# A change to a kernel

A Trainium2 kernel in raw Bass. Each change is traced through the code before it is run; then its result is given, and at the end why.

## The inputs

From the reference program:

~~~python
kernel_name = 'mk_vit_tower_d1_tok_img256_r4_304ad4'
~~~

The reference program's inputs, by name, type and shape:

~~~text
x: float32 [4, 64, 64, 64]
L0_tok_conv1_w: float32 [16, 64]
L0_tok_conv1_b: float32 [16]
L0_tok_bn_gamma: float32 [16]
L0_tok_bn_beta: float32 [16]
L0_tok_bn_mean: float32 [16]
L0_tok_bn_var: float32 [16]
L0_tok_conv2_w: float32 [9, 16]
L0_tok_conv2_b: float32 [9]
L0_attn_Wq: float32 [64, 64]
L0_attn_bq: float32 [64]
L0_attn_Wk: float32 [64, 64]
L0_attn_bk: float32 [64]
L0_attn_Wv: float32 [64, 64]
L0_attn_bv: float32 [64]
L0_ffn_router_w: float32 [32, 64]
L0_ffn_router_b: float32 [32]
L0_ffn_W1: float32 [32, 64, 16]
L0_ffn_b1: float32 [32, 16]
L0_ffn_W2: float32 [32, 16, 64]
L0_ffn_b2: float32 [32, 64]
~~~

## The kernel

This version passes the check below. Parts that the changes do not touch are left out, as marked.

~~~python
import numpy as np
import concourse.bass as bass
from concourse import mybir
from contextlib import ExitStack
F32 = mybir.dt.float32
F32R = mybir.dt.float32r
I32 = mybir.dt.int32
ALU = mybir.AluOpType
ACT = mybir.ActivationFunctionType
AX_X = mybir.AxisListType.X
ds = bass.ds
B, C, IMG, W = 4, 64, 64, 64
O, TAPS = 16, 9
D = W
HH = 2
TILES = IMG // HH
S = TILES * 128
QB = 1024
BT = QB // 128
NQ = S // QB
BLOCKS = B * NQ
PAIRS = TILES // 2
E, H = 32, 16
FT = E * H // 128
RING = 8
GRING = NQ + 1
SCALE = float(D) ** -0.5
EPS = 1e-5
BIG = 2.0 ** 100
RSQRT_SEED = float(0x5F3759DF)
SAFE_SCORE = 60.0
NORM_LIMIT = 2 * SAFE_SCORE ** 2 / (SCALE ** 2 * (D + 1))
ONCE = dict(w2c=TAPS * 128, wqm=128, wqb=128, wkm=128, wkb=128,
            w1m=E * H, w1b=E * H, mask=E * H, rm=E, rb=E, wvm=130, wvb=130)
KEPT = dict(w1c=128, bn=5, b2c=TAPS, ident=128, w2=FT * D, b2=D, desc=E, e0=128)
def columns(parts):
    at, out = 0, {}
    for name, n in parts.items():
        out[name] = (at, at + n)
        at += n
    return out, at
ONCE_AT, ONCE_N = columns(ONCE)
KEPT_AT, KEPT_N = columns(KEPT)
TAPS_OF = " ".join(f"tap{t}" for t in range(TAPS))
NBANK = 3
TWO = ("g", "nm", "hid")
def at(i, names):
    return [f"{n}@{i}" for n in names.split()]
def opening_groups():
    return {
        -1: [*at(0, "c1 " + TAPS_OF), *at(1, "c1 tap0 tap1"), *at(0, "xt"), *at(1, "tap2"), *at(0, "g"),
             *at(1, "tap3"), *at(0, "nm")],
        0: at(1, "tap4 tap5"),
        1: at(1, "tap6"),
        2: [*at(1, "tap7 tap8"), *at(2, "c1 tap0 tap1")],
        3: at(1, "xt"),
        4: at(2, "tap2 tap3 tap4 tap5"),
        5: [*at(1, "g"), *at(2, "tap6 tap7")],
        6: [*at(2, "tap8"), *at(3, "c1 tap0 tap1")],
        7: [*at(1, "nm"), *at(2, "xt")],
        8: at(3, "tap2 tap3 tap4"),
        9: [*at(2, "g"), *at(3, "tap5 tap6 tap7 tap8")],
        11: [*at(2, "nm"), *at(3, "xt")],
        12: at(3, "g"),
        13: at(3, "nm"),
    }
def second_groups():
    m, i, j = 0, 4, 5
    return {
        1: [*at(i, "c1"), *at(m, "pz0 pz1")],
        2: at(i, "tap0"),
        3: at(i, "tap1 tap2"),
        4: [*at(i, "tap3"), *at(m, "yt"), *at(i, "tap4 tap5")],
        5: at(i, "tap6 tap7"),
        6: [*at(m, "lg"), *at(i, "tap8")],
        7: at(j, "c1"),
        8: [*at(j, "tap0"), *at(m, "ot"), *at(j, "tap1")],
        9: [*at(m, "hid0"), *at(i, "xt"), *at(j, "tap2")],
        10: [*at(m, "hid1"), *at(j, "tap3")],
        11: [*at(i, "g"), *at(j, "tap4")],
        12: [*at(m, "hid2"), *at(i, "nm"), *at(j, "tap5")],
        13: [*at(m, "hid3"), *at(j, "tap6 tap7")],
        14: [*at(j, "tap8"), *at(m, "o2")],
        16: [*at(m, "fin"), *at(j, "xt g nm")],
    }
def usual_groups(n):
    m, i = n - 1, n + NQ
    groups = {
        1: [*at(i, "c1"), *at(m, "pz0 pz1")],
        2: at(i, "tap0"),
        3: at(i, "tap1 tap2"),
        4: at(m, "yt"),
        5: at(i, "tap3 tap4 tap5"),
        6: [*at(i, "tap6"), *at(m, "lg")],
        7: at(i, "tap7 tap8"),
        8: at(m, "ot"),
        9: at(m, "hid0"),
        10: [*at(m, "hid1"), *at(i, "xt")],
        11: at(i, "g"),
        12: at(m, "hid2"),
        13: [*at(m, "hid3"), *at(i, "nm")],
        14: at(m, "o2"),
        16: at(m, "fin"),
    }
    if i < BLOCKS:
        return groups
    return {g: [f for f in names if f.endswith(f"@{m}")] for g, names in groups.items()}
def whole_plan():
    return [opening_groups(), second_groups(), *(usual_groups(n) for n in range(2, BLOCKS + 1))]
def split(fill):
    name, i = fill.split("@")
    return name, int(i)
class Banks:
    def __init__(self, plan):
        self.of, count, k = {}, [0] * NBANK, 0
        self.before_block = []
        for groups in plan:
            self.before_block.append(list(count))
            for g in sorted(groups):
                for fill in groups[g]:
                    mine = []
                    for _ in range(2 if fill.startswith(TWO) else 1):
                        mine.append((k, count[k]))
                        count[k] += 1
                        k = (k + 1) % NBANK
                    self.of[fill] = mine
    def bank(self, fill, part=0):
        return self.of[fill][part][0]
    def earlier(self, fill, part=0):
        return self.of[fill][part][1]
    def nth(self, fill, part=0):
        return self.of[fill][part][1] + 1
def vit_block_kernel(nc, x, once, kept, out):
    plan = whole_plan()
    banks_of = Banks(plan)
    with ExitStack() as ctx:
        def sb(name, shape, dt=F32):
            return ctx.enter_context(nc.sbuf_tensor(name, shape, dt))
        def sem(name):
            return ctx.enter_context(nc.semaphore(name))
# ... lines 141 to 156 left out
        onehot = sb("onehot", [128, BT, E])
        onehot_t = sb("onehot_t", [128, 512], F32R)
        hidden = sb("hidden", [128, FT, 2, 512])
        o2_sb = sb("o2_sb", [128, 512])
        out_sb = sb("out_sb", [128, 2, BT, D])
        stat = sb("stat", [128, 8, BT])
        g_square = sb("g_square", [128, 2, 512], F32R)
        ones = sb("ones", [128, 128], F32R)
        norm_max = sb("norm_max", [128, 2, 2 * NQ])
        first_scale = sb("first_scale", [128, 1])
        flag = sb("flag", [128, 1], I32)
        g_tile = sb("g_tile", [128, 2, 128])
        max4 = sb("max4", [128, 2, 4])
        neg_max = sb("neg_max", [128, TILES])
        w = sb("w", [128, KEPT_N])
# ... lines 172 to 179 left out
        wqk = sb("wqk", [64, 2, 128])
        a_w = sb("a_w", [128, 128])
# ... lines 182 to 185 left out
        load = {n: staged[:, a:z] for n, (a, z) in ONCE_AT.items()}
# ... lines 187 to 189 left out
        scores = ctx.enter_context(nc.psum_tensor("scores", [128, 2, QB], F32))
        z_ps = ctx.enter_context(nc.psum_tensor("z_ps", [128, 512], F32))
        banks = [ctx.enter_context(nc.psum_tensor(f"bank{k}", [128, 512], F32)) for k in range(NBANK)]
        kept_loaded, once_loaded, once_rest_loaded = sem("kept_loaded"), sem("once_loaded"), sem("once_rest_loaded")
        kept_first_loaded, qk_loaded = sem("kept_first_loaded"), sem("qk_loaded")
        x_first_loaded = sem("x_first_loaded")
        x_loaded = [sem("x_loaded0"), sem("x_loaded1")]
        qk_weights_ready, a_written, a_ready = sem("qk_weights_ready"), sem("a_written"), sem("a_ready")
# ... lines 198 to 200 left out
        filled = [sem(f"filled{k}") for k in range(NBANK)]
        drained = [sem(f"drained{k}") for k in range(NBANK)]
        scores_ready, probs_ready, pv_done = sem("scores_ready"), sem("probs_ready"), sem("pv_done")
        scores_ready_again, probs_ready_again = sem("scores_ready_again"), sem("probs_ready_again")
        pv_done_again = sem("pv_done_again")
        z_copied = sem("z_copied")
        conv1_low_ready = sem("conv1_low_ready")
        xn_ready, keys_ready = sem("xn_ready"), sem("keys_ready")
        y_ready, onehot_ready = sem("y_ready"), sem("onehot_ready")
        out_stored = [sem("out_stored0"), sem("out_stored1")]
        flag_ready, first_scale_ready = sem("flag_ready"), sem("first_scale_ready")
        g_tile_ready = sem("g_tile_ready")
        max_scores_ready, max_scores_read = sem("max_scores_ready"), sem("max_scores_read")
        diag_ready, shifted_ready, shifted_copied = sem("diag_ready"), sem("shifted_ready"), sem("shifted_copied")
        block = ctx.enter_context(nc.Block())
        def groups_of(n):
            return [(g, plan[n].get(g, [])) for g in range(-1, PAIRS + 1)]
        def rows_of(r):
            return slice(64 * r, 64 * r + 64)
        @block.sync
        def _(sp):
            def load_image(b, lo, hi, loaded):
                for half in range(HH):
                    r0, r1 = max(lo, 1 - half), min(hi, TILES + 2 - half)
                    i0 = half * TILES + r0 - 1
                    sp.dma_start(xin[half * C:(half + 1) * C, b % 2, r0:r1, :],
                                 x[b, :, i0:i0 + r1 - r0, :]).then_inc(loaded, 16)
            def store_block(m):
                fin = f"fin@{m}"
                sp.wait_ge(drained[banks_of.bank(fin)], banks_of.nth(fin))
                for half in range(HH):
                    rows = out.rearrange("b (c h q t) w -> b q h c (t w)", c=C, h=HH, q=NQ)
                    sp.dma_start(rows[m // NQ, m % NQ, half, :, :],
                                 out_sb[half * C:(half + 1) * C, m % 2, :, :].rearrange("c t w -> c (t w)")
                                 ).then_inc(out_stored[m % 2], 16)
            first, taps, rest_of_it = KEPT_AT["b2c"][1], ONCE_AT["w2c"][1], ONCE_AT["wkb"][1]
            sp.dma_start(w[:, 0:first], kept[:, 0:first]).then_inc(kept_first_loaded, 16)
            sp.dma_start(staged[:, 0:taps], once[:, 0:taps]).then_inc(once_loaded, 16)
            load_image(0, 0, BT + 2, x_first_loaded)
            sp.dma_start(staged[0:D, taps:rest_of_it], once[0:D, taps:rest_of_it]).then_inc(qk_loaded, 16)
            sp.dma_start(w[:, first:], kept[:, first:]).then_inc(kept_loaded, 16)
            load_image(0, BT + 2, TILES + 2, x_loaded[0])
            sp.dma_start(staged[:, rest_of_it:], once[:, rest_of_it:]).then_inc(once_rest_loaded, 16)
# ... lines 244 to 250 left out
                sp.wait_ge(out_stored[k], 32 * BLOCKS // 2)
        @block.gpsimd
        def _(pool):
            P = nc.gpsimd
            P.memset(xn_block[:, :, 0:1], 1.0)
            P.memset(y_block[:, :, 0:1], 1.0)
            P.memset(ones[:, :].bitcast(F32), 1.0)
            P.memset(norm_max[:, :, :], 0.0)
            pool.drain()
            P.engine_nop().then_inc(constants_ready, 1)
            P.memset(onehot_t[:, :].bitcast(F32), 0.0)
            P.memset(router_w[:, :], 0.0)
            P.memset(b2_w[:, :], 0.0)
            pool.drain()
            pool.wait_ge(kept_loaded, 16)
            for r in range(2):
                P.tensor_copy(b2_w[64 * r:64 * r + E, 64 * r:64 * r + D], keep["b2"][0:E, :])
                pool.drain()
            pool.wait_ge(once_rest_loaded, 16)
            P.tensor_tensor(wv_w[:, :], load["wvm"], load["wvb"], ALU.subtract)
            for r in range(2):
# ... lines 272 to 284 left out
            for i in range(BLOCKS):
                pool.wait_ge(xn_ready, i + 1)
                P.tensor_copy(keys[:, i // NQ % 2, i % NQ * BT:(i % NQ + 1) * BT, :],
                              xn_block[:, :, :]).then_inc(keys_ready, 1)
        @block.tensor
        def _(pe):
            T = nc.tensor
            def wait_free(fill, part=0):
                if banks_of.earlier(fill, part):
                    pe.wait_ge(drained[banks_of.bank(fill, part)], banks_of.earlier(fill, part))
            def wait_drained(fill, part=0):
                pe.wait_ge(drained[banks_of.bank(fill, part)], banks_of.nth(fill, part))
            def fill(full):
                name, i = split(full)
                wait_free(full)
                if full.startswith(TWO):
                    wait_free(full, 1)
                mine = banks[banks_of.bank(full)]
                done = filled[banks_of.bank(full)]
                par, q = i // NQ % 2, i % NQ
                if name == "c1":
                    if full == "c1@0":
                        pe.wait_ge(x_first_loaded, 32)
                    elif full == "c1@1":
                        pe.wait_ge(qk_weights_ready, 1)
                        T.matmul(z_ps[:, 0:128], wqk[:, 0, :], wqk[:, 1, :], start=True,
                                 stop=True).then_inc(a_written, 1)
                        pe.wait_ge(x_loaded[par], 32 * (i // NQ // 2 + 1))
                    else:
                        pe.wait_ge(x_loaded[par], 32 * (i // NQ // 2 + 1))
                    T.matmul(mine[:, :], keep["w1c"], xin[:, par, q * BT + 1:(q + 1) * BT + 1, :],
                             start=True, stop=True).then_inc(done, 1)
                elif name.startswith("tap"):
                    t = int(name[3:])
# ... lines 319 to 322 left out
                    T.matmul(mine[:, :], conv2_w[:, t * 128:(t + 1) * 128], conv1_split[:, :],
                             start=True, stop=True).then_inc(done, 1)
                elif name in ("xt", "yt"):
                    if full == "xt@0":
# ... lines 327 to 336 left out
                elif name == "g":
                    if full == "g@0":
                        pe.wait_ge(a_ready, 1)
                    wait_drained(f"xt@{i}")
                    for r in range(2):
                        T.matmul(banks[banks_of.bank(full, r)][:, :], a_w[rows_of(r), :],
                                 keys_t[rows_of(r), par, q * 512:(q + 1) * 512], start=True,
                                 stop=True).then_inc(filled[banks_of.bank(full, r)], 1)
                elif name == "nm":
                    for r in range(2):
                        wait_drained(f"g@{i}", r)
                        T.matmul(banks[banks_of.bank(full, r)][:, :], ones[:, :], g_square[:, r, :], start=True,
                                 stop=True).then_inc(filled[banks_of.bank(full, r)], 1)
                elif name.startswith("pz"):
                    if name == "pz0":
                        pe.wait_ge(z_copied, i + 1)
                    for j in range(2):
                        jj = 2 * int(name[2:]) + j
# ... lines 355 to 369 left out
                elif name.startswith("hid"):
# ... lines 371 to 376 left out
                    for r in range(2):
                        T.matmul(banks[banks_of.bank(full, r)][:, :], w1[rows_of(r), cols], y_t[rows_of(r), :],
                                 start=False, stop=True).then_inc(filled[banks_of.bank(full, r)], 1)
                elif name == "o2":
                    T.matmul(mine[:, :], b2_high[:, :], onehot_t[:, :], start=True, stop=False)
                    T.matmul(mine[:, :], b2_low[:, :], onehot_t[:, :], start=False, stop=False)
                    for f in range(FT):
                        for r in range(2):
                            wait_drained(f"hid{f}@{i}", r)
                            last = T.matmul(mine[rows_of(r), :], w2[:, f, :], hidden[:, f, r, :],
                                            start=False, stop=(f == FT - 1))
# ... lines 388 to 393 left out
            def score(n, g, c):
                for r in range(2):
                    last = T.matmul(scores[:, c, r * 512:(r + 1) * 512],
                                    keys_t[rows_of(r), n // NQ % 2, g * 128:(g + 1) * 128],
                                    g_t[rows_of(r), n % GRING, c, :], start=True, stop=True)
                return last
            def into_z(n, g):
                for r in range(2):
                    for c in range(2):
                        last = T.matmul(z_ps[rows_of(c), :], keys[:, n // NQ % 2, 2 * g + r, :],
                                        probs[:, (2 * g + c) % RING, r * 512:(r + 1) * 512],
                                        start=(g == 0 and r == 0), stop=(g == PAIRS - 1 and r == 1))
                return last
            def usual_score(n, g):
                for c in range(2):
                    unit = (n * PAIRS + g) * 2 + c
                    if unit > 1:
                        pe.wait_ge(probs_ready, unit - 1)
                    score(n, g, c).then_inc(scores_ready, 1)
            def usual_weigh(n, g):
                if g == 0 and n:
                    pe.wait_ge(z_copied, n)
                pe.wait_ge(probs_ready, (n * PAIRS + g) * 2 + 2)
                into_z(n, g).then_inc(pv_done, 1)
            def attend_again():
                into_z(0, PAIRS - 2)
                into_z(0, PAIRS - 1)
                for g in range(PAIRS):
                    for c in range(2):
                        if g or c:
                            pe.wait_ge(probs_ready_again, max(1, 2 * g + c - 1))
                        score(0, g, c).then_inc(scores_ready_again, 1)
                    if 0 < g < PAIRS - 1:
                        pe.wait_ge(probs_ready_again, 2 * g)
                        into_z(0, g - 1).then_inc(pv_done_again, 1)
                pe.wait_ge(probs_ready_again, 2 * PAIRS)
            def find_max(b):
                def tile(r):
                    for u in range(2):
                        pe.wait_ge(g_tile_ready, (r + 16 * b) * 2 + (u + 1))
                        for part in range(4):
                            if not isinstance(r, int) or b or part > 1 or u:
                                pe.wait_ge(max_scores_read, (r + 16 * b) * 8 + (4 * u + part - 1))
                            for c in range(2):
                                last = T.matmul(scores[:, part % 2, c * 512:(c + 1) * 512], g_tile[rows_of(c), u, :],
                                                keys_t[rows_of(c), b % 2, part * 512:(part + 1) * 512],
                                                start=True, stop=True)
                            last.then_inc(max_scores_ready, 1)
                def shift(q):
                    for r in range(2):
                        pe.wait_ge(diag_ready, (q + NQ * b) * 2 + (r + 1))
                        if q + b:
                            pe.wait_ge(shifted_copied, (q + NQ * b) * 2 + (r - 1))
                        T.matmul(banks[r][:, :], a_w[rows_of(r), :],
                                 keys_t[rows_of(r), b % 2, q * 512:(q + 1) * 512], start=True, stop=False)
                        T.matmul(banks[r][:, :], keep["e0"], diag[:, r, :, :].rearrange("p j n -> p (j n)"),
                                 start=False, stop=True).then_inc(shifted_ready, 1)
                for k in range(NBANK):
                    pe.wait_ge(drained[k], banks_of.before_block[max(1, NQ * b)][k])
                pe.wait_ge(probs_ready, max(2 * PAIRS * NQ * b, 2 * PAIRS))
                tile(0)
                with pe.Fori(1, TILES // 2) as r:
                    tile(r)
                for q in range(NQ):
                    shift(q)
                pe.wait_ge(max_scores_read, 128 * (b + 1))
                pe.wait_ge(shifted_copied, 8 * (b + 1))
            def shift_if_needed(b):
                pe.wait_ge(flag_ready, NQ * (b + 1))
                with pe.If(pe.value_load(flag[0:1, 0:1], min_val=0, max_val=1)):
                    find_max(b)
                    if b == 0:
                        attend_again()
                with pe.Else():
                    pe.sem_inc(max_scores_ready, 4 * TILES)
                    pe.sem_inc(shifted_ready, S // 512)
            pe.wait_ge(kept_first_loaded, 16)
            for n in range(BLOCKS + 1):
                b = n // NQ
                if n % NQ == 0 and 0 < b < B:
                    wait_drained(f"xt@{n + NQ - 1}")
                    for r in range(2):
                        wait_drained(f"g@{n + NQ - 1}", r)
                    pe.wait_ge(keys_ready, NQ * (b + 1))
                    shift_if_needed(b)
                for g, names in groups_of(n):
                    if n < BLOCKS and 0 <= g < PAIRS:
                        if n == 0 and g % (PAIRS // NQ) == 0:
                            wait_drained(f"xt@{g // (PAIRS // NQ)}")
                        if g == 0 and b == 0:
                            for r in range(2):
                                wait_drained(f"g@{n}", r)
                        usual_score(n, g)
                    if g == 0 and n:
                        for pair in (PAIRS - 2, PAIRS - 1):
                            usual_weigh(n - 1, pair)
                    for full in names:
                        fill(full)
                    if n < BLOCKS and 0 < g < PAIRS and g % 2 == 0:
# ... lines 493 to 500 left out
        def _(act):
            A = nc.scalar
            def wait_filled(full, part=0):
                act.wait_ge(filled[banks_of.bank(full, part)], banks_of.nth(full, part))
            def drain(full):
                name, i = split(full)
                mine = banks[banks_of.bank(full)]
                done = drained[banks_of.bank(full)]
                if name == "c1":
                    wait_filled(full)
                    A.activation(conv1_split[:, :], mine[:, :], ACT.Relu, bias=bn[:, 1:2], scale=bn[:, 0:1])
                    A.activation(conv1_full[64:128, :], mine[64:128, :], ACT.Relu, bias=bn[64:128, 1:2],
                                 scale=bn[64:128, 0:1]).then_inc(done, 1)
                    if full == "c1@1":
                        act.wait_ge(a_written, 1)
                        A.copy(a_w[:, :], z_ps[:, 0:128]).then_inc(a_ready, 1)
                elif name == "xt":
                    wait_filled(full)
                    A.copy(keys_t[:, i // NQ % 2, i % NQ * 512:(i % NQ + 1) * 512], mine[:, :]).then_inc(done, 1)
                elif name == "yt":
                    wait_filled(full)
                    A.copy(y_t[:, :], mine[:, :]).then_inc(done, 1)
                elif name == "g":
                    for r in range(2):
                        wait_filled(full, r)
                        k = banks_of.bank(full, r)
                        A.activation(g_square[:, r, :], banks[k][:, :], ACT.Square)
                        A.copy(g_t[:, i % GRING, r, :], banks[k][:, :]).then_inc(drained[k], 1)
                elif name == "ot":
                    wait_filled(full)
                    dst = onehot_t[:, :].rearrange("p (jj k q) -> p jj k q", jj=2, k=2)
                    src = mine[:, 0:BT // 4 * 128].rearrange("p (jj q) -> p jj q", q=128)
                    for t in range(4):
                        r0 = 64 * (t % 2)
                        last = A.copy(dst[r0:r0 + E, :, t // 2, :], src[t * E:(t + 1) * E])
                    last.then_inc(done, 1)
                elif name.startswith("hid"):
                    for r in range(2):
                        wait_filled(full, r)
                        k = banks_of.bank(full, r)
                        A.activation(hidden[:, int(name[3:]), r, :], banks[k][:, :],
                                     ACT.Relu).then_inc(drained[k], 1)
            def exponentiate(n, g, c):
                unit = (n * PAIRS + g) * 2 + c
                act.wait_ge(scores_ready, unit + 1)
                if unit >= RING:
                    act.wait_ge(pv_done, (unit - RING) // 2 + 1)
                A.activation(probs[:, unit % RING, :], scores[:, c, :], ACT.Exp,
                             scale=SCALE if n else first_scale[:, 0:1]).then_inc(probs_ready, 1)
            def exponentiate_again(g, c):
                unit = 2 * g + c
                act.wait_ge(scores_ready_again, unit + 1)
                if unit >= RING:
                    act.wait_ge(pv_done_again, (unit - RING) // 2 + 1)
                A.activation(probs[:, unit % RING, :], scores[:, c, :], ACT.Exp,
                             scale=SCALE).then_inc(probs_ready_again, 1)
            def find_max(b):
                def tile(r, t):
                    for u in range(2):
                        if t or u:
                            if not (b == 0 and t == 0 and u == 1):
                                act.wait_ge(max_scores_ready, (r + 16 * b) * 8 + (4 * u - 4))
                        A.copy(g_tile[:, u, :], tiles_of_g(b, r, u)).then_inc(g_tile_ready, 1)
                def tiles_of_g(b, r, u):
                    flat = g_t[:, :, u, :].rearrange("p k n -> p k n")
                    return flat[:, (r // (BT // 2) + NQ * b) % GRING, (r % (BT // 2)) * 128:(r % (BT // 2)) * 128 + 128]
                act.drain()
                for r in range(TILES // 2):
                    tile(r, r)
                for q in range(NQ):
                    for r in range(2):
                        act.wait_ge(shifted_ready, (q + NQ * b) * 2 + (r + 1))
                        A.copy(g_t[:, (NQ * b + q) % GRING, r, :], banks[r][:, :]).then_inc(shifted_copied, 1)
                act.drain()
            def shift_if_needed(b):
                act.wait_ge(flag_ready, NQ * (b + 1))
                with act.If(act.value_load(flag[0:1, 0:1], min_val=0, max_val=1)):
                    find_max(b)
                    if b == 0:
                        for g in range(PAIRS):
                            for c in range(2):
                                exponentiate_again(g, c)
                with act.Else():
                    act.sem_inc(g_tile_ready, TILES)
                    act.sem_inc(shifted_copied, S // 512)
            act.wait_ge(once_loaded, 16)
            A.copy(conv2_w[:, :], load["w2c"]).then_inc(weights_high_ready, 1)
            act.wait_ge(bn_ready, 1)
            for n in range(BLOCKS + 1):
                if n % NQ == 0 and 0 < n // NQ < B:
                    shift_if_needed(n // NQ)
                for g, names in groups_of(n):
                    if n < BLOCKS and 0 <= g < PAIRS:
                        if n == 0 and g == 0:
                            act.wait_ge(first_scale_ready, 1)
                        for c in range(2):
                            exponentiate(n, g, c)
# ... lines 598 to 602 left out
        def _(dve):
            V = nc.vector
            def settle():
                dve.drain()
            def wide(v, n):
                return v.unsqueeze(v.ndim).broadcast_to([*v.shape, n])
            def rsqrt(dst, v, half):
                V.tensor_scalar(half.bitcast(I32), v.bitcast(I32), 1, None, ALU.logical_shift_right)
                settle()
                V.tensor_scalar(dst.bitcast(I32), half.bitcast(I32), -1.0, RSQRT_SEED, ALU.mult, ALU.add)
                settle()
                for _ in range(3):
                    V.scalar_tensor_tensor(half, dst, -0.5, dst, ALU.mult, ALU.mult)
                    settle()
                    V.tensor_tensor(half, half, v, ALU.mult)
                    settle()
                    V.scalar_tensor_tensor(dst, half, 1.5, dst, ALU.add, ALU.mult)
                    settle()
            total, var, scratch, rstd = (stat[:, k, :] for k in range(4))
            def normalise(src):
                V.reduce_sum(total, src, AX_X)
                settle()
                V.scalar_tensor_tensor(centred[:, :, :], wide(total, D), -1.0 / D, src, ALU.mult, ALU.add)
                settle()
                V.tensor_tensor(squares[:, :, :], centred[:, :, :], centred[:, :, :], ALU.mult)
                settle()
                V.reduce_sum(total, squares[:, :, :], AX_X)
                settle()
                V.tensor_scalar(var, total, 1.0 / D, EPS, ALU.mult, ALU.add)
                settle()
                rsqrt(rstd, var, scratch)
            def write_normalised(dst):
                return V.tensor_tensor(dst[:, :, 1:D], centred[:, :, 1:D], wide(rstd, D - 1), ALU.mult)
            def residual(i):
                slot = i % (2 * NQ)
                return hres[:, slot * BT:(slot + 1) * BT, :]
            def layernorm(i):
                settle()
                normalise(residual(i))
                if i:
                    dve.wait_ge(keys_ready, i)
                    wait_filled(f"xt@{i - 1}")
                write_normalised(xn_block).then_inc(xn_ready, 1)
            def wait_filled(full, part=0):
                dve.wait_ge(filled[banks_of.bank(full, part)], banks_of.nth(full, part))
            def drain(full, opening):
                name, i = split(full)
                k = banks_of.bank(full)
                bank, done = banks[k], drained[k]
                par, q = i // NQ % 2, i % NQ
                if name == "c1":
                    dve.wait_ge(done, banks_of.nth(full))
                    V.tensor_tensor(conv1_split[64:128, :], conv1_full[64:128, :],
                                    conv1_split[64:128, :].bitcast(F32), ALU.subtract).then_inc(conv1_low_ready, 1)
                    if full == "c1@0":
                        dve.wait_ge(qk_loaded, 16)
                        V.tensor_tensor(wqk[:, 0, :], load["wqm"][0:64], load["wqb"][0:64], ALU.subtract)
                        V.tensor_tensor(wqk[:, 1, :], load["wkm"][0:64], load["wkb"][0:64],
                                        ALU.subtract).then_inc(qk_weights_ready, 1)
                    if opening and i:
                        layernorm(i - 1)
                elif name.startswith("tap"):
                    t = int(name[3:])
                    mine = residual(i)
                    dh, dw = divmod([4, 0, 1, 2, 3, 5, 6, 7, 8][t], 3)
# ... lines 668 to 671 left out
                    if full == "tap0@0":
                        dve.wait_ge(x_first_loaded, 32)
                    elif t == 0:
                        dve.wait_ge(x_loaded[par], 32 * (i // NQ // 2 + 1))
                    wait_filled(full)
                    V.scalar_tensor_tensor(dst, flt, keep["b2c"][:, t:t + 1], pix, ALU.add,
                                           ALU.mult).then_inc(done, 1)
                    settle()
                    if t:
                        V.tensor_tensor(mine[:, :, lo:hi], mine[:, :, lo:hi], dst, ALU.add)
                    if t == TAPS - 1 and (not opening or i == NQ - 1):
                        layernorm(i)
                elif name == "nm":
                    for r in range(2):
                        wait_filled(full, r)
                        kr = banks_of.bank(full, r)
                        V.reduce_max(norm_max[:, par, q * 2 + r:q * 2 + r + 1], banks[kr][:, :],
                                     AX_X).then_inc(drained[kr], 1)
                    raise_flag(par)
                    if i == 0:
                        worst = stat[:, 7, 0:1]
                        settle()
                        V.reduce_max(worst, norm_max[:, 0, 0:2], AX_X)
                        settle()
                        V.tensor_scalar(first_scale[:, :], worst, NORM_LIMIT, SCALE, ALU.is_le,
                                        ALU.mult).then_inc(first_scale_ready, 1)
                elif name.startswith("pz"):
                    p = int(name[2:])
                    wait_filled(full)
                    both = bank[:, 0:260].rearrange("p (j a w) -> p j a w", j=2, a=2)
                    rs = stat[:, 4, :].rearrange("p (j a) -> p j a", a=2)[:, 2 * p:2 * p + 2, :]
                    V.reciprocal(rs, both[:, :, :, D])
                    settle()
                    rows = h2[:, :, :].rearrange("p (j a) w -> p j a w", a=2)[:, 2 * p:2 * p + 2]
                    V.tensor_tensor(rows, both[:, :, :, 0:D], wide(rs, D), ALU.mult).then_inc(done, 1)
                    if p:
                        settle()
# ... lines 709 to 729 left out
                elif name == "o2":
                    wait_filled(full)
                    V.tensor_copy(o2_sb[:, :], bank[:, :]).then_inc(done, 1)
                elif name == "fin":
                    wait_filled(full)
                    if i > 1:
                        dve.wait_ge(out_stored[i % 2], 32 * (i // 2))
                    V.scalar_tensor_tensor(out_sb[:, i % 2, :, :], bank[:, :].rearrange("p (t w) -> p t w", w=D), 0.0,
                                           h2[:, :, :], ALU.max, ALU.add).then_inc(done, 1)
            def find_max(b):
                def tile(r):
                    for u in range(2):
                        for part in range(4):
                            dve.wait_ge(max_scores_ready, (r + 16 * b) * 8 + (4 * u + part + 1))
                            V.reduce_max(max4[:, u, part:part + 1], scores[:, part % 2, :],
                                         AX_X).then_inc(max_scores_read, 1)
                        settle()
                        V.tensor_reduce(neg_max[:, ds(r * 2 + u, 1)], max4[:, u, :], AX_X, ALU.max, negate=True)
                def shift(q):
                    for r in range(2):
                        if q + b:
                            dve.wait_ge(shifted_ready, (q + NQ * b) * 2 + (r - 1))
                        mine = neg_max[:, q * BT:(q + 1) * BT].rearrange("p (j a) -> p j a", a=2)[:, :, r]
                        V.tensor_tensor(diag[:, r, :, :], ident.unsqueeze(1).broadcast_to([128, 4, 128]),
                                        wide(mine, 128), ALU.mult).then_inc(diag_ready, 1)
                with dve.Fori(0, TILES // 2) as r:
                    tile(r)
                settle()
                for q in range(NQ):
                    shift(q)
            def raise_flag(par):
                worst = stat[:, 6, 0:1]
                settle()
                V.reduce_max(worst, norm_max[:, par, :], AX_X)
                settle()
                V.tensor_scalar(flag[:, :], worst, NORM_LIMIT, None, ALU.is_gt).then_inc(flag_ready, 1)
            def shift_if_needed(b):
                dve.wait_ge(flag_ready, NQ * (b + 1))
                with dve.If(dve.value_load(flag[0:1, 0:1], min_val=0, max_val=1)):
                    find_max(b)
                with dve.Else():
                    dve.sem_inc(max_scores_read, 4 * TILES)
                    dve.sem_inc(diag_ready, S // 512)
            for par in range(2):
                V.memset(xin[0:64, par, 0:1, :], 0.0)
                V.memset(xin[64:128, par, TILES + 1:TILES + 2, :], 0.0)
            dve.wait_ge(kept_first_loaded, 16)
            V.tensor_scalar(bn[:, 2:3], keep["bn"][:, 4:5], EPS, None, ALU.add)
            V.tensor_tensor(bn[:, 5:6], keep["bn"][:, 0:1], keep["bn"][:, 1:2], ALU.subtract)
# ... lines 779 to 782 left out
            V.scalar_tensor_tensor(bn[:, 1:2], bn[:, 5:6], bn[:, 0:1], keep["bn"][:, 3:4], ALU.mult,
                                   ALU.add).then_inc(bn_ready, 1)
            dve.wait_ge(weights_high_ready, 1)
            for p in (32, 96):
                rows = slice(p, p + 32)
                last = V.tensor_tensor(conv2_w[rows, :], load["w2c"][rows], conv2_w[rows, :].bitcast(F32),
                                       ALU.subtract)
            last.then_inc(conv2_ready, 1)
            dve.wait_ge(constants_ready, 1)
            for n in range(BLOCKS + 1):
                if n % NQ == 0 and 0 < n // NQ < B:
                    shift_if_needed(n // NQ)
                if n:
                    dve.wait_ge(pv_done, n * PAIRS)
                    V.tensor_copy(z_sb[:, :], z_ps[:, :]).then_inc(z_copied, 1)
                for g, names in groups_of(n):
                    for full in names:
                        drain(full, n == 0)
                if n == 0:
                    shift_if_needed(0)
                    dve.wait_ge(pool_weights_ready, 1)
def _pack(parts, at, n):
    buf = np.zeros((128, n), np.float32)
    for name, a in parts.items():
        lo, hi = at[name]
        buf[:a.shape[0], lo:hi] = a.reshape(a.shape[0], -1)
    return buf
def _less_row0(w, bias):
    main, base = np.array(w), np.zeros_like(w)
    main[0] = bias
    base[1:] = w[0:1]
    return main, base
def kernel(**inputs):
# ... lines 816 to 824 left out
    def twice(m, axis):
        return np.concatenate([m, m], axis)
    def value_diag(m, one):
        v = np.zeros((128, 130), np.float32)
        for k in range(2):
            v[64 * k:64 * k + 64, 65 * k:65 * k + 64] = m
            v[64 * k, 65 * k + 64] = one
        return v
# ... lines 833 to 849 left out
    kept = _pack(dict(ident=np.eye(128, dtype=np.float32), w1c=w1c.reshape(128, 128), w2=w2,
                      b2=a["L0_ffn_b2"], desc=np.tile(np.arange(E, 0, -1, dtype=np.float32), (128, 1)),
                      bn=np.tile(bn, (8, 1)), b2c=np.tile(a["L0_tok_conv2_b"][order], (128, 1)), e0=e0),
# ... lines 853 to 855 left out
    args = [nc.dram_tensor(n, v.shape, F32, kind="ExternalInput").ap() for n, v in arrays.items()]
    out = nc.dram_tensor("out_dram", (B, S, D), F32, kind="ExternalOutput").ap()
# ... lines 858 to 861 left out
~~~

## The check

Each version is built for the chip and then run in the instruction-level simulator with its race detector on. The run must end, and the outputs must be finite and agree with the reference within bounds. A version can fail by a data race, a semaphore race, a deadlock, NaN or inf, wrong values, a read of memory that it has not written, or a refusal by the build. The simulator fills memory that was never written with NaN and refuses most reads of bytes that still belong to an earlier tile.

## Change 1, to the kernel above

~~~diff
--- before.py
+++ after.py
@@ -29,7 +29,10 @@
 BIG = 2.0 ** 100
 RSQRT_SEED = float(0x5F3759DF)
 SAFE_SCORE = 60.0
-NORM_LIMIT = 2 * SAFE_SCORE ** 2 / (SCALE ** 2 * (D + 1))
+BIAS_AT = 4
+DB = D + 1
+GUARD_STEPS = 4
+GUARD_LIMIT = (SAFE_SCORE / (SCALE * (D + BIAS_AT ** 2))) ** 32
 ONCE = dict(w2c=TAPS * 128, wqm=128, wqb=128, wkm=128, wkb=128,
             w1m=E * H, w1b=E * H, mask=E * H, rm=E, rb=E, wvm=130, wvb=130)
 KEPT = dict(w1c=128, bn=5, b2c=TAPS, ident=128, w2=FT * D, b2=D, desc=E, e0=128)
@@ -43,13 +46,14 @@
 KEPT_AT, KEPT_N = columns(KEPT)
 TAPS_OF = " ".join(f"tap{t}" for t in range(TAPS))
 NBANK = 3
-TWO = ("g", "nm", "hid")
+TWO = ("g", "hid")
+NONE = ("pow",)
 def at(i, names):
     return [f"{n}@{i}" for n in names.split()]
 def opening_groups():
+    first = "c1 tap0 tap1 tap2 pow0 tap3 pow1 tap4 pow2 tap5 pow3 tap6 pow4 tap7 pow5 tap8"
     return {
-        -1: [*at(0, "c1 " + TAPS_OF), *at(1, "c1 tap0 tap1"), *at(0, "xt"), *at(1, "tap2"), *at(0, "g"),
-             *at(1, "tap3"), *at(0, "nm")],
+        -1: [*at(0, first), *at(1, "c1 tap0 tap1"), *at(0, "xt"), *at(1, "tap2"), *at(0, "g"), *at(1, "tap3")],
         0: at(1, "tap4 tap5"),
         1: at(1, "tap6"),
         2: [*at(1, "tap7 tap8"), *at(2, "c1 tap0 tap1")],
@@ -57,12 +61,11 @@
         4: at(2, "tap2 tap3 tap4 tap5"),
         5: [*at(1, "g"), *at(2, "tap6 tap7")],
         6: [*at(2, "tap8"), *at(3, "c1 tap0 tap1")],
-        7: [*at(1, "nm"), *at(2, "xt")],
+        7: at(2, "xt"),
         8: at(3, "tap2 tap3 tap4"),
         9: [*at(2, "g"), *at(3, "tap5 tap6 tap7 tap8")],
-        11: [*at(2, "nm"), *at(3, "xt")],
+        11: at(3, "xt"),
         12: at(3, "g"),
-        13: at(3, "nm"),
     }
 def second_groups():
     m, i, j = 0, 4, 5
@@ -78,10 +81,10 @@
         9: [*at(m, "hid0"), *at(i, "xt"), *at(j, "tap2")],
         10: [*at(m, "hid1"), *at(j, "tap3")],
         11: [*at(i, "g"), *at(j, "tap4")],
-        12: [*at(m, "hid2"), *at(i, "nm"), *at(j, "tap5")],
+        12: [*at(m, "hid2"), *at(j, "tap5")],
         13: [*at(m, "hid3"), *at(j, "tap6 tap7")],
         14: [*at(j, "tap8"), *at(m, "o2")],
-        16: [*at(m, "fin"), *at(j, "xt g nm")],
+        16: [*at(m, "fin"), *at(j, "xt g")],
     }
 def usual_groups(n):
     m, i = n - 1, n + NQ
@@ -98,7 +101,7 @@
         10: [*at(m, "hid1"), *at(i, "xt")],
         11: at(i, "g"),
         12: at(m, "hid2"),
-        13: [*at(m, "hid3"), *at(i, "nm")],
+        13: at(m, "hid3"),
         14: at(m, "o2"),
         16: at(m, "fin"),
     }
@@ -119,7 +122,7 @@
             for g in sorted(groups):
                 for fill in groups[g]:
                     mine = []
-                    for _ in range(2 if fill.startswith(TWO) else 1):
+                    for _ in range(0 if fill.startswith(NONE) else 2 if fill.startswith(TWO) else 1):
                         mine.append((k, count[k]))
                         count[k] += 1
                         k = (k + 1) % NBANK
@@ -160,9 +163,10 @@
         o2_sb = sb("o2_sb", [128, 512])
         out_sb = sb("out_sb", [128, 2, BT, D])
         stat = sb("stat", [128, 8, BT])
-        g_square = sb("g_square", [128, 2, 512], F32R)
-        ones = sb("ones", [128, 128], F32R)
-        norm_max = sb("norm_max", [128, 2, 2 * NQ])
+        ones = sb("ones", [128, 128])
+        centred_qk = sb("centred_qk", [64, 2, DB])
+        row_mean = sb("row_mean", [64, 2])
+        power = sb("power", [DB, 2, DB])
         first_scale = sb("first_scale", [128, 1])
         flag = sb("flag", [128, 1], I32)
         g_tile = sb("g_tile", [128, 2, 128])
@@ -208,6 +212,7 @@
         xn_ready, keys_ready = sem("xn_ready"), sem("keys_ready")
         y_ready, onehot_ready = sem("y_ready"), sem("onehot_ready")
         out_stored = [sem("out_stored0"), sem("out_stored1")]
+        centred_ready, power_written, power_read = sem("centred_ready"), sem("power_written"), sem("power_read")
         flag_ready, first_scale_ready = sem("flag_ready"), sem("first_scale_ready")
         g_tile_ready = sem("g_tile_ready")
         max_scores_ready, max_scores_read = sem("max_scores_ready"), sem("max_scores_read")
@@ -254,14 +259,19 @@
             P = nc.gpsimd
             P.memset(xn_block[:, :, 0:1], 1.0)
             P.memset(y_block[:, :, 0:1], 1.0)
-            P.memset(ones[:, :].bitcast(F32), 1.0)
-            P.memset(norm_max[:, :, :], 0.0)
+            P.memset(ones[:, :], 1.0)
             pool.drain()
             P.engine_nop().then_inc(constants_ready, 1)
             P.memset(onehot_t[:, :].bitcast(F32), 0.0)
             P.memset(router_w[:, :], 0.0)
             P.memset(b2_w[:, :], 0.0)
             pool.drain()
+            pool.wait_ge(qk_loaded, 16)
+            P.tensor_tensor(wqk[:, 0, :], load["wqm"][0:64], load["wqb"][0:64], ALU.subtract)
+            P.tensor_tensor(wqk[:, 1, :], load["wkm"][0:64], load["wkb"][0:64], ALU.subtract)
+            pool.drain()
+            P.tensor_scalar(centred_qk[:, :, D], wqk[:, :, 0], 1.0 / BIAS_AT, None,
+                            ALU.mult).then_inc(qk_weights_ready, 1)
             pool.wait_ge(kept_loaded, 16)
             for r in range(2):
                 P.tensor_copy(b2_w[64 * r:64 * r + E, 64 * r:64 * r + D], keep["b2"][0:E, :])
@@ -294,8 +304,23 @@
                     pe.wait_ge(drained[banks_of.bank(fill, part)], banks_of.earlier(fill, part))
             def wait_drained(fill, part=0):
                 pe.wait_ge(drained[banks_of.bank(fill, part)], banks_of.nth(fill, part))
+            def power_step(k):
+                if k == 0:
+                    pe.wait_ge(centred_ready, 1)
+                    T.matmul(z_ps[0:DB, 0:DB], centred_qk[:, 0, :], centred_qk[:, 1, :], start=True,
+                             stop=True).then_inc(power_written, 1)
+                else:
+                    pe.wait_ge(power_read, k)
+                    before = power[:, (k - 1) % 2, :]
+                    rows, lhs = (128, ones[0:DB, :]) if k > GUARD_STEPS else (DB, before)
+                    T.matmul(z_ps[0:rows, k % 2 * DB:(k % 2 + 1) * DB], lhs, before, start=True,
+                             stop=True).then_inc(power_written, 1)
             def fill(full):
                 name, i = split(full)
+                if name.startswith("pow"):
+                    power_step(int(name[3:]))
+                if name.startswith(NONE):
+                    return
                 wait_free(full)
                 if full.startswith(TWO):
                     wait_free(full, 1)
@@ -307,7 +332,7 @@
                         pe.wait_ge(x_first_loaded, 32)
                     elif full == "c1@1":
                         pe.wait_ge(qk_weights_ready, 1)
-                        T.matmul(z_ps[:, 0:128], wqk[:, 0, :], wqk[:, 1, :], start=True,
+                        T.matmul(z_ps[:, 256:384], wqk[:, 0, :], wqk[:, 1, :], start=True,
                                  stop=True).then_inc(a_written, 1)
                         pe.wait_ge(x_loaded[par], 32 * (i // NQ // 2 + 1))
                     else:
@@ -341,11 +366,6 @@
                     for r in range(2):
                         T.matmul(banks[banks_of.bank(full, r)][:, :], a_w[rows_of(r), :],
                                  keys_t[rows_of(r), par, q * 512:(q + 1) * 512], start=True,
-                                 stop=True).then_inc(filled[banks_of.bank(full, r)], 1)
-                elif name == "nm":
-                    for r in range(2):
-                        wait_drained(f"g@{i}", r)
-                        T.matmul(banks[banks_of.bank(full, r)][:, :], ones[:, :], g_square[:, r, :], start=True,
                                  stop=True).then_inc(filled[banks_of.bank(full, r)], 1)
                 elif name.startswith("pz"):
                     if name == "pz0":
@@ -459,7 +479,7 @@
                 pe.wait_ge(max_scores_read, 128 * (b + 1))
                 pe.wait_ge(shifted_copied, 8 * (b + 1))
             def shift_if_needed(b):
-                pe.wait_ge(flag_ready, NQ * (b + 1))
+                pe.wait_ge(flag_ready, 1)
                 with pe.If(pe.value_load(flag[0:1, 0:1], min_val=0, max_val=1)):
                     find_max(b)
                     if b == 0:
@@ -480,7 +500,7 @@
                     if n < BLOCKS and 0 <= g < PAIRS:
                         if n == 0 and g % (PAIRS // NQ) == 0:
                             wait_drained(f"xt@{g // (PAIRS // NQ)}")
-                        if g == 0 and b == 0:
+                        if g == 0:
                             for r in range(2):
                                 wait_drained(f"g@{n}", r)
                         usual_score(n, g)
@@ -504,6 +524,13 @@
                 act.wait_ge(filled[banks_of.bank(full, part)], banks_of.nth(full, part))
             def drain(full):
                 name, i = split(full)
+                if name.startswith("pow") and int(name[3:]) <= GUARD_STEPS:
+                    k = int(name[3:])
+                    act.wait_ge(power_written, k + 1)
+                    A.activation(power[:, k % 2, :], z_ps[0:DB, k % 2 * DB:(k % 2 + 1) * DB],
+                                 ACT.Square if k == GUARD_STEPS else ACT.Copy).then_inc(power_read, 1)
+                if name.startswith(NONE):
+                    return
                 mine = banks[banks_of.bank(full)]
                 done = drained[banks_of.bank(full)]
                 if name == "c1":
@@ -513,7 +540,7 @@
                                  scale=bn[64:128, 0:1]).then_inc(done, 1)
                     if full == "c1@1":
                         act.wait_ge(a_written, 1)
-                        A.copy(a_w[:, :], z_ps[:, 0:128]).then_inc(a_ready, 1)
+                        A.copy(a_w[:, :], z_ps[:, 256:384]).then_inc(a_ready, 1)
                 elif name == "xt":
                     wait_filled(full)
                     A.copy(keys_t[:, i // NQ % 2, i % NQ * 512:(i % NQ + 1) * 512], mine[:, :]).then_inc(done, 1)
@@ -524,7 +551,6 @@
                     for r in range(2):
                         wait_filled(full, r)
                         k = banks_of.bank(full, r)
-                        A.activation(g_square[:, r, :], banks[k][:, :], ACT.Square)
                         A.copy(g_t[:, i % GRING, r, :], banks[k][:, :]).then_inc(drained[k], 1)
                 elif name == "ot":
                     wait_filled(full)
@@ -573,7 +599,7 @@
                         A.copy(g_t[:, (NQ * b + q) % GRING, r, :], banks[r][:, :]).then_inc(shifted_copied, 1)
                 act.drain()
             def shift_if_needed(b):
-                act.wait_ge(flag_ready, NQ * (b + 1))
+                act.wait_ge(flag_ready, 1)
                 with act.If(act.value_load(flag[0:1, 0:1], min_val=0, max_val=1)):
                     find_max(b)
                     if b == 0:
@@ -645,8 +671,22 @@
                 write_normalised(xn_block).then_inc(xn_ready, 1)
             def wait_filled(full, part=0):
                 dve.wait_ge(filled[banks_of.bank(full, part)], banks_of.nth(full, part))
+            def judge():
+                norm, safe = stat[:, 6, 0:1], stat[:, 7, 0:1]
+                dve.wait_ge(power_written, GUARD_STEPS + 2)
+                k = GUARD_STEPS + 1
+                V.reduce_sum(norm, z_ps[:, k % 2 * DB:(k % 2 + 1) * DB], AX_X)
+                settle()
+                V.tensor_scalar(safe, norm, GUARD_LIMIT, None, ALU.is_le)
+                settle()
+                V.tensor_scalar(first_scale[:, :], safe, SCALE, None, ALU.mult).then_inc(first_scale_ready, 1)
+                V.tensor_scalar(flag[:, :], safe, -1.0, 1.0, ALU.mult, ALU.add).then_inc(flag_ready, 1)
             def drain(full, opening):
                 name, i = split(full)
+                if name.startswith("pow"):
+                    if int(name[3:]) > GUARD_STEPS:
+                        judge()
+                    return
                 k = banks_of.bank(full)
                 bank, done = banks[k], drained[k]
                 par, q = i // NQ % 2, i % NQ
@@ -655,10 +695,12 @@
                     V.tensor_tensor(conv1_split[64:128, :], conv1_full[64:128, :],
                                     conv1_split[64:128, :].bitcast(F32), ALU.subtract).then_inc(conv1_low_ready, 1)
                     if full == "c1@0":
-                        dve.wait_ge(qk_loaded, 16)
-                        V.tensor_tensor(wqk[:, 0, :], load["wqm"][0:64], load["wqb"][0:64], ALU.subtract)
-                        V.tensor_tensor(wqk[:, 1, :], load["wkm"][0:64], load["wkb"][0:64],
-                                        ALU.subtract).then_inc(qk_weights_ready, 1)
+                        dve.wait_ge(qk_weights_ready, 1)
+                        V.reduce_sum(row_mean[:, :], wqk[:, :, 1:D], AX_X)
+                        settle()
+                        V.tensor_scalar(centred_qk[:, :, 0], row_mean[:, :], -1.0 / D, None, ALU.mult)
+                        V.scalar_tensor_tensor(centred_qk[:, :, 1:D], wide(row_mean[:, :], D - 1), -1.0 / D,
+                                               wqk[:, :, 1:D], ALU.mult, ALU.add).then_inc(centred_ready, 1)
                     if opening and i:
                         layernorm(i - 1)
                 elif name.startswith("tap"):
@@ -681,20 +723,6 @@
                         V.tensor_tensor(mine[:, :, lo:hi], mine[:, :, lo:hi], dst, ALU.add)
                     if t == TAPS - 1 and (not opening or i == NQ - 1):
                         layernorm(i)
-                elif name == "nm":
-                    for r in range(2):
-                        wait_filled(full, r)
-                        kr = banks_of.bank(full, r)
-                        V.reduce_max(norm_max[:, par, q * 2 + r:q * 2 + r + 1], banks[kr][:, :],
-                                     AX_X).then_inc(drained[kr], 1)
-                    raise_flag(par)
-                    if i == 0:
-                        worst = stat[:, 7, 0:1]
-                        settle()
-                        V.reduce_max(worst, norm_max[:, 0, 0:2], AX_X)
-                        settle()
-                        V.tensor_scalar(first_scale[:, :], worst, NORM_LIMIT, SCALE, ALU.is_le,
-                                        ALU.mult).then_inc(first_scale_ready, 1)
                 elif name.startswith("pz"):
                     p = int(name[2:])
                     wait_filled(full)
@@ -757,14 +785,8 @@
                 settle()
                 for q in range(NQ):
                     shift(q)
-            def raise_flag(par):
-                worst = stat[:, 6, 0:1]
-                settle()
-                V.reduce_max(worst, norm_max[:, par, :], AX_X)
-                settle()
-                V.tensor_scalar(flag[:, :], worst, NORM_LIMIT, None, ALU.is_gt).then_inc(flag_ready, 1)
             def shift_if_needed(b):
-                dve.wait_ge(flag_ready, NQ * (b + 1))
+                dve.wait_ge(flag_ready, 1)
                 with dve.If(dve.value_load(flag[0:1, 0:1], min_val=0, max_val=1)):
                     find_max(b)
                 with dve.Else():
~~~

### Trace

1. The diff, in order.
 - Constants: `NORM_LIMIT` goes; `BIAS_AT=4`, `DB=65`, `GUARD_STEPS=4` and `GUARD_LIMIT` arrive.
 - Plan: `nm` fills (two banks each) go; `pow0`..`pow5` enter group -1 with zero banks, so `Banks` renumbers.
 - SBUF: `g_square` and `norm_max` go; `ones` becomes F32; `centred_qk [64,2,65]`, `row_mean [64,2]` and `power [65,2,65]` are new.
 - Semaphores: `centred_ready`, `power_written` and `power_read` are new.
 - Pool: now writes `wqk` and `centred_qk[:, :, D]`, and increments `qk_weights_ready`.
 - PE: `power_step` uses `z_ps` columns 0..129; the `a_w` product moves from columns 0:128 to 256:384; the `nm` branch goes; `flag_ready` is awaited at 1; score waits on `g@n` for every b.
 - ACT: copies the power steps to `power`; no longer writes `g_square`; reads `z_ps[:, 256:384]`.
 - DVE: `judge` replaces `raise_flag`; the `c1@0` drain builds `centred_qk`.

2. Names and plan. Is `NORM_LIMIT` or `raise_flag` still used in a printed line? Every printed use is removed. `at(m, "hid3")` and `at(i, "g")` are lists, so the filter for i >= BLOCKS still works. `"pow"` starts with neither `g` nor `hid`, and `"pz"` does not match `NONE`. `of["pow0@0"]` is an empty list, and each `drain` and `fill` returns before `bank(...)` indexes it. Closed.

3. Bank ring, first trips. c1@0 bank 0, tap0 1, tap1 2, tap2 0, tap3 1, tap4 2, tap5 0, tap6 1, tap7 2, tap8 0, c1@1 1. Counts come from one table shared by the PE, ACT and DVE, and each fill waits for the prior drain of its bank. ACT and DVE increments of one `drained[k]` therefore stay serial: the next fill starts only after the previous drain. The middle and late blocks lose `nm` on all three engines alike. No stale count is left.

4. Writers before the first read of `centred_qk`. Pool waits `qk_loaded` 16, writes both halves of `wqk`, drains, and writes column 64 from `wqk[:, :, 0]` with `.then_inc(qk_weights_ready, 1)`. DVE waits for that, sums columns 1..63, settles, writes column 0, and writes columns 1..63 with `centred_ready`. PE's `pow0` waits `centred_ready`, which covers column 64 through DVE's wait. All 65 columns are written. The two DVE writes are disjoint, and the increment sits on the later one on a strict FIFO queue. Pool operands are all in SBUF.

5. Power chain. k=0: PE writes `z_ps[0:65, 0:65]`, `power_written`=1; ACT waits 1, writes `power[:,0]`, `power_read`=1. k=1: PE waits 1, reads `power[:,0]`, writes columns 65:130; ACT waits 2 and writes `power[:,1]`. k=3: PE reads `power[:,0]` and ACT writes `power[:,1]`. k=4: PE reads `power[:,1]` and writes columns 0:65; ACT waits 5 and writes the square into `power[:,0]`, whose last reader, k=3, has incremented. k=5: PE waits `power_read` 5 and multiplies `ones[0:65,:]` (128 columns) by `power[:,0]` into `z_ps[0:128, 65:130]`. DVE waits `power_written` 6 and reads the same columns on 128 partitions. `ones` comes from Pool before `constants_ready`. Does PE order itself after that write? `qk_weights_ready` follows it on Pool, past three drains, and reaches PE through `centred_ready`. Closed.

6. Can the chain deadlock? PE order: c1, tap0, tap1, tap2, pow0, tap3, and so on. `pow0` needs only DVE's c1@0 drain, which needs ACT's c1 drain and Pool; Pool needs only a load. `tap3` needs tap0 drained, which DVE does right after c1. ACT's pow0..pow4 stand between its c1@0 and c1@1. DVE's `judge` stands after tap7, and PE issues pow5 after tap7 and before tap8. No engine waits on something behind its own queue.

7. `z_ps` neighbours. After pow5 PE issues tap8@0, then c1@1, whose first product writes `z_ps[:, 256:384]`. Is that ordered with `judge` reading `z_ps[:, 65:130]`? c1@1 waits `drained[1]` 3, which is tap6, and `qk_weights_ready`; neither comes after `judge`. The bytes are disjoint: columns 65..129 against 256..383. The bank and quadrants are the same, and the Trainium skill's PSUM page says a PE write meeting a DVE read there raises PSUM_COLLISION whatever the columns. ACT's copy of 256:384 is likewise unordered with `judge`.

8. How near are those accesses? PE may write once tap6 is drained. DVE must first finish tap6's add, tap7's multiply and its add, each over about 512 elements, with drains, before `judge`. The PE product is short and comes early in that gap. ACT's copy follows `pe.wait_ge(x_loaded[par], ...)`, the c1@1 matmul and two activations, so it can come near `judge`; that pair is two reads. No wait forbids an overlap, but byte-wise there is no conflict. PE's `start=True` clears bits, not data, and no accumulating group is open in that bank then.

9. Later users of `z_ps`. `into_z(0,0)` waits `probs_ready`; ACT's first exponent waits `first_scale_ready`, which DVE raises after reading `z_ps`. ACT's a_w copy comes before that exponent in its own queue. Ordered.

10. The guard's values. `wqk` columns 1.. hold rows less row 0; subtracting their sum over 64, with column 0 as minus that mean, restores a centred matrix. Column 64 is bias/4, which pairs with an input of 4, so the squared input norm is at most 64+16=80. Steps 1..4 give M^T M raised to powers 1, 2, 4, 8; the sum of squares bounds ||M||^32. The limit is (60·8/80)^32 = 6^32, about 8e24, which fits fp32. Small weights may underflow towards 0, which still gives safe=1. safe=1 gives first_scale=SCALE and flag=0; safe=0 gives 0 and 1, which suits `attend_again`. An infinite sum would need a norm near 16.

11. Waits that went with `nm`. It waited for `g@i` drained; now `if g == 0` makes every block n wait for both parts before scoring. For n=5, `g@5` comes in group 16 of block 1. Its `g_t` slot 0 was last read by block 0's scores, and ACT's wait on `filled` for g@5 follows those on PE's queue. `flag_ready` reaches 1 once, and all three engines that branch wait for 1. The flag is never rewritten, so all batches take one branch consistently. ACT's `find_max` begins with `act.drain()` over its own `g_t` writes; the PE still waits for every bank through `before_block`. Closed.

12. DVE details. `norm`, `safe` and the two results have settles between dependent steps. `stat` rows 6 and 7 have no other printed user. The tap accumulations keep their own settle. `power` starts at partition 0, a PSUM input appears once per instruction, and all PSUM writes are fp32. SBUF shrinks: 4096 bytes of `g_square` go and two 520-byte tiles come.

13. Weighing. Counts, writers, order and algebra close. The riskiest new access is `judge`'s read of `z_ps[:, 65:130]` beside the unordered `z_ps[:, 256:384]` product. It is closed at byte level by the move to column 256, and in time by the DVE work before `judge`, though not by a semaphore. The forecast is a pass, with a bank-conflict report as the main danger.

Verdict before the run: it passes the check (chance of passing: 66 in 100).

### Result

The version failed with a data race.

~~~text
PsumBankConflict: PSUM bank conflict (core 0): DVE READ(z_ps) and the earlier PE WRITE(z_ps) both use PSUM bank 4, partitions 0-31, and nothing orders them: the earlier instruction is PE instruction #17 and engine DVE is only synchronized with PE instructions through #15.
Prior Instruction I-225 :  PE Matmult wait:S[qk_weights_ready]>=1 out=[dt.float32@z_ps_set+256:[[512, 128], [1, 128]]] in=[dt.float32@wqk_set+128:[[256, 64], [1, 128]], dt.float32@wqk_set:[[256, 64], [1, 128]]] start_tensor_calc=True stop_tensor_calc=True tile_size=(64, 128) tile_position=(0, 0)  update:S[a_written]++1
Current Instruction I-8159 : DVE TensorReduce wait:S[power_written]>=6 out=[dt.float32@stat_set+48:[[64, 128], [1, 1]]] in=[dt.float32@z_ps_set+65:[[512, 128], [1, 65]]] op=AluOpType.add axis=AxisListType.X 
~~~

## Trying a fix

Step 7 of the trace found it. PE #17 is the `a_w` product into `z_ps+256`, and the DVE read at `z_ps+65` is `judge`, synchronized through #15, which is `pow5`. The product has to wait for `judge`; `flag_ready` signals that, and ACT's copy then follows too.

~~~diff
--- before.py
+++ after.py
@@ -333,4 +333,5 @@
                     elif full == "c1@1":
                         pe.wait_ge(qk_weights_ready, 1)
+                        pe.wait_ge(flag_ready, 1)
                         T.matmul(z_ps[:, 256:384], wqk[:, 0, :], wqk[:, 1, :], start=True,
                                  stop=True).then_inc(a_written, 1)
~~~

`flag_ready` rises once, on the last instruction of `judge`, past the settles after its PSUM read, so both the product and ACT's copy come later. `judge` needs only `pow5` and DVE's work through `tap7@0`, all issued ahead of `c1@1`, so no cycle arises. Banks, counts and space stay the same. The remaining risk is a second fault among waits lost with `nm`, or in left-out lines; a pass is the likelier outcome. Chance of passing: 86 in 100.

The patched version passed the check.

The pass confirms that the added wait ends the reported conflict; the patched version was not run on a chip. It cures the fault: `flag_ready` follows the read in `judge`, and ACT's copy follows through `a_written`. It gives up the overlap of `judge` with the weights product and with the PE work queued behind it. A separate semaphore raised by the `reduce_sum` itself would hold PE for less of `judge`; no run tested that. The increment of `flag_ready` must stay where it is, because the branches read `flag` behind it.

## Why change 1 failed

PSUM accesses by two engines must be ordered by bank and quadrant, not by address. The Trainium skill's PSUM page states this, and the check applies it. In the original kernel DVE's first read of `z_ps` stood behind `pv_done`, and so behind the weights product in PE's queue.

A run on the chip can go wrong when the two accesses overlap in time: the page gives `PSUM_COLLISION`, wrong reads and status 1004 (not run for this kernel).

The trace in hindsight. Step 7 reached the exact pair and the deciding rule, then the verdict set them aside. Step 8 wrote "No wait forbids an overlap, but byte-wise there is no conflict", and step 13 closed it "in time by the DVE work". Bytes are not the unit for PSUM, and durations are not an order. The timing guess is also weak: `pow5` needs `power_read` 5 from ACT. If that comes late, DVE may already stand at `power_written` 6, while PE runs `pow5`, `tap8` and the product back to back.

Step 8 also dismissed ACT's copy of `z_ps[:, 256:384]` against `judge` because "that pair is two reads". The skill page counts reads against reads as collisions. The message does not name that pair; the patched version orders it too. The printed waits of `judge` and `c1@1`, with the page already cited, sufficed to forecast the failure.

To carry over. When a change puts a new cross-engine user into a PSUM bank that already has one, require a semaphore order, direct or through another engine, for every pair of accesses by different engines on the same bank and quadrant. Disjoint columns, read-only pairs and estimated durations do not close it.
